# A change to a kernel

A Trainium2 kernel in Tile. Each change is traced through the code before it is run; then its result is given, and at the end why.

## The inputs

From the reference program:

~~~python
kernel_name = 'mk_gnn_resnorm_d2_gnn_r8_989f23'
~~~

The reference program's inputs, by name, type and shape:

~~~text
x: float32 [12500, 64]
src: int32 [400000]
dst: int32 [400000]
edge_attr_64: float32 [400000, 64]
L0_gnn_W1_l: float32 [64, 64]
L0_gnn_b1_l: float32 [64]
L0_gnn_W1_r: float32 [64, 64]
L0_gnn_W2_l: float32 [64, 64]
L0_gnn_b2_l: float32 [64]
L0_gnn_W2_r: float32 [64, 64]
L1_gnn_Wq: float32 [64, 64]
L1_gnn_bq: float32 [64]
L1_gnn_Wk: float32 [64, 64]
L1_gnn_bk: float32 [64]
L1_gnn_We: float32 [64, 64]
L1_gnn_be: float32 [64]
L1_gnn_Wv: float32 [64, 64]
L1_gnn_bv: float32 [64]
~~~

## The kernel

This version passes the check below. Parts that the changes do not touch are left out, as marked.

~~~python
from contextlib import ExitStack
import numpy as np
import concourse.bass as bass
import concourse.tile as tile
from concourse import mybir
from concourse._compat import with_exitstack
from concourse.bass import ds
from concourse.masks import make_identity
F32 = mybir.dt.float32
F16 = mybir.dt.float16
BF16 = mybir.dt.bfloat16
F8 = mybir.dt.float8e4
I32 = mybir.dt.int32
AF = mybir.ActivationFunctionType
ALU = mybir.AluOpType
AX = mybir.AxisListType
ET = mybir.EngineType
PSUM = bass.MemoryType.PSUM
DRAM = bass.MemoryType.DRAM
P = 128
D = 64
H = 4
DH = D // H
TPG = 25
WIN = 256
WIN_LOG2 = 8
NBB = 7
EPS = 1e-5
N_NODES = 12500
N_EDGES = 400000
NB = -(-N_NODES // P)
NT = N_EDGES // P
B1 = 44
B2 = 60
START = 3000
XB = 14
AHEAD = 400
DMAX = 5
LOWS = 8
F1 = D + 1
HEAD = 625
OVER = 375
ROWS = NT + 40
QUARTERS = [(s, min(25, NB - s)) for s in range(0, NB, 25)]
PLAN = 5
SG = 125
CUT = (12, 13)
SPAN = ((0.87, 8.0), (0.94, 8.0))
TT = 5
GW = 52
MARGIN = 1600
BACK = 256
UNIT = 16.0
HOTS = (10, 10)
WINS = (4, 3)
def edges_before(d):
    return N_EDGES * (min(d, N_NODES) / N_NODES) ** 0.5
def windows_of(block):
    best, cut = [0.0] + [1e30] * P, [None] * (P + 1)
    for a in range(P):
        for n in range(1, min(DMAX, P - a) + 1):
            m = edges_before(block * P + a + n) - edges_before(block * P + a)
            t = int(-(-(m + 5 * m ** 0.5 + 2) // P))
            cost = t * (263 + 25.5 * n)
            if best[a] + cost < best[a + n]:
                best[a + n], cut[a + n] = best[a] + cost, (a, n, t)
    found, a = [], P
    while a:
        found.append(cut[a])
        a = cut[a][0]
    return found[::-1]
class Plan:
    def __init__(self, b0, b1):
        self.blocks, pieces = [], []
        for b in range(b0, b1):
            of_block = []
            for a, n, t in windows_of(b):
                of_block.append((a, n, len(pieces), t))
                pieces += [(b * P + a, j) for j in range(t)]
            self.blocks.append(of_block)
        self.batches = []
        for q in range(0, len(pieces), P):
            part = pieces[q:q + P]
            lo = max(0, int(edges_before(part[0][0]) // P) - 16)
            hi = min(NT, int(edges_before(part[-1][0]) // P) + 17)
            head = hi + max(j for _, j in part) < HEAD
            assert head or max(lo - 1, 0) >= OVER
            self.batches.append((lo, hi - lo, any(j for _, j in part), head))
        pieces += [(N_NODES, 0)] * (-len(pieces) % P)
        self.table = np.array([[d, d * NB, 0, j, j + 1] for d, j in pieces], np.float32)
        self.table = self.table.reshape(-1, P, PLAN).transpose(1, 0, 2)
PLANS = Plan(0, B1), Plan(B1, B2)
PLAN_TABLE = np.ascontiguousarray(np.concatenate([p.table for p in PLANS], axis=1))
def first_group(block):
    return int((edges_before(block * P) - MARGIN) // (TT * P))
@with_exitstack
def tile_gnn(ctx: ExitStack, tc, x, src, dst, edge, W1l, b1l, W1r, W2l, b2l, W2r,
             Wq, bq, Wk, bk, We, be, Wv, bv, plan, out):
    nc = tc.nc
    N, E = N_NODES, N_EDGES
    assert x.shape[0] == N and src.shape[0] == E
    TS = sum(CUT)
    ES = TS * P
    assert E == SG * ES
    NP = NB * P
    TMAX = max(CUT)
# ... lines 107 to 112 left out
    G0 = first_group(B1)
    NG = NT // TT - G0
    BASE = B1 * P - BACK
    NACC = NP - BASE + GW
    dram = ctx.enter_context(tc.tile_pool(name="dram", bufs=1, space=DRAM))
    kv_tab = dram.tile([NP, 2 * D], F32, name="kv_tab")
    q_tab = dram.tile([NP + P, 3 * D], BF16, name="q_tab")
    x1_tab = dram.tile([P, NB, D], F32, name="x1_tab")
    h_tab = dram.tile([P, NB, D], F32, name="h_tab")
    t1_tab = dram.tile([NP, 3 * F1], BF16, name="t1_tab")
    t2_tab = dram.tile([NP, 3 * F1], BF16, name="t2_tab")
    head_tab = dram.tile([HEAD, 2, P], F32, name="head_tab")
    tail_tab = dram.tile([ROWS - OVER, 2, P], F32, name="tail_tab")
    f_tab = dram.tile([NT], F32, name="f_tab")
    f2_tab = dram.tile([2 * SG], F32, name="f2_tab")
    f5_tab = dram.tile([NT // TT], F32, name="f5_tab")
    a_tabs = [dram.tile([P, NB * P], F8, name=f"a_tab{b}") for b in range(B1)]
    fast = ctx.enter_context(ExitStack())
    const = fast.enter_context(tc.tile_pool(name="const", bufs=1))
    ends = fast.enter_context(tc.tile_pool(name="ends", bufs=8))
    def rows(table, b, nb):
        return table[b * P:(b + nb) * P, :].rearrange("(b p) d -> p b d", p=P)
    ident = const.tile([P, P], F32, name="ident")
    make_identity(nc, ident)
    iota = const.tile([P, P], F32, name="iota")
    nc.gpsimd.iota(iota, pattern=[[1, P]], base=0, channel_multiplier=0, allow_small_or_imprecise_dtypes=True)
    part = const.tile([P, 1], F32, name="part")
    nc.gpsimd.iota(part, pattern=[[0, 1]], base=0, channel_multiplier=1, allow_small_or_imprecise_dtypes=True)
    ones = const.tile([3, P], BF16, name="ones")
    nc.vector.memset(ones, 1.0)
    ones_col = const.tile([P, 1], F32, name="ones_col")
    nc.vector.memset(ones_col, 1.0)
    eps = const.tile([P, 1], F32, name="eps")
    nc.vector.memset(eps, EPS)
    w1 = const.tile([D + 1, 2, D], F32, name="w1")
    w2 = const.tile([D + 1, 2, D], F32, name="w2")
    wkvq = const.tile([D + 1, 3 * D], F32, name="wkvq")
    we2 = const.tile([P, P], F32, name="we2")
    be8 = const.tile([3, 8, D], BF16, name="be8")
    nc.vector.memset(we2, 0.0)
    startb = const.tile([P, SG, 2], F32, name="startb")
    start_i = const.tile([1, SG, 2], I32, name="start_i")
    rec = const.tile([P, NB], F32, name="rec")
    cnt = const.tile([P, NB], F32, name="cnt")
    raw = const.tile([P, NB], F32, name="raw")
    bad = const.tile([P, 32], F32, name="bad")
    nc.vector.memset(bad, 0.0)
    bad_i = const.tile([1, 1], I32, name="bad_i")
    def gather_rows(to, table, idx):
        nc.gpsimd.indirect_dma_start(out=to, out_offset=None, in_=table,
                                     in_offset=bass.IndirectOffsetOnAxis(ap=idx, axis=0))
    def layer_norm(work, y, nb, to, most):
        def per_row(a):
            return a[:, :nb].rearrange("p (b o) -> p b o", o=1).to_broadcast([P, nb, D])
        m = work.tile([P, most], F32, name="ln_m")
# ... lines 168 to 170 left out
        sq = work.tile([P, most, D], F32, name="ln_sq", bufs=1)
        nc.scalar.activation(sq[:, :nb, :], y, AF.Square)
        v = work.tile([P, most], F32, name="ln_v")
# ... lines 174 to 177 left out
    def per_node(r, b, nb):
        return r[:, b:b + nb].rearrange("p (b o) -> p b o", o=1).to_broadcast([P, nb, D])
    def together(*streams):
        going = [[gen, total, part, 0.0] for gen, total, part in streams]
        while going:
            first = min(going, key=lambda g: g[2][0] + g[3] / g[1] * (g[2][1] - g[2][0]))
            cost = next(first[0], None)
            if cost is None:
                going.remove(first)
            else:
                first[3] += cost
    sage = fast.enter_context(ExitStack())
    big = sage.enter_context(tc.tile_pool(name="big", bufs=1))
    node = sage.enter_context(tc.tile_pool(name="node", bufs=2))
    ps = sage.enter_context(tc.tile_pool(name="ps", bufs=1, space=PSUM))
    def misc():
        return ps.tile([P, 512], F32, name="misc", bufs=2)
    def first_destinations():
        firsts_i = prep.tile([SG, TS], I32, name="firsts_i")
        nc.sync.dma_start(firsts_i, dst.rearrange("(g t e) -> g t e", t=TS, e=P)[:, :, 0])
        firsts = prep.tile([SG, TS], F32, name="firsts")
        nc.vector.tensor_copy(firsts, firsts_i)
        nc.sync.dma_start(f_tab.rearrange("(g t) -> g t", t=TS), firsts)
        f5 = prep.tile([SG, TS // TT], F32, name="f5")
        nc.vector.tensor_copy(f5, firsts.rearrange("g (a t) -> g a t", t=TT)[:, :, 0])
        nc.sync.dma_start(f5_tab.rearrange("(g t) -> g t", t=TS // TT), f5)
        f2 = prep.tile([SG, 2], F32, name="f2")
# ... lines 205 to 207 left out
    def edges_table(k):
        size = 2 * TT * P
        at = k // HEAD % 2 * 4 * size
        by_tile = space[:SG, at:at + 4 * size].bitcast(I32).rearrange("g (i t e) -> g i t e", t=TT, e=P)
        s_k, d_k = by_tile[:, 0, :, :], by_tile[:, 1, :, :]
        for to, ends in ((s_k, src), (d_k, dst)):
            nc.sync.dma_start(to, ends[k * P:(k + HEAD) * P].rearrange("(g t e) -> g t e", t=TT, e=P))
        e_k = space[:SG, at + 2 * size:at + 4 * size].bitcast(F32).rearrange("g (t k e) -> g t k e", k=2, e=P)
        hi = e_k[:, :, 1, :].bitcast(I32)
        nc.vector.tensor_scalar(hi, s_k, 7, None, op0=ALU.arith_shift_right)
        nc.vector.tensor_scalar(s_k, s_k, P - 1, None, op0=ALU.bitwise_and)
        nc.vector.scalar_tensor_tensor(e_k[:, :, 0, :], d_k, float(NB), hi, op0=ALU.mult, op1=ALU.add)
        nc.scalar.copy(e_k[:, :, 1, :], s_k)
        if k == 0:
            nc.sync.dma_start(head_tab.rearrange("(g t) k e -> g t k e", t=TT), e_k)
        a = max(k, OVER)
        nc.sync.dma_start(tail_tab[a - OVER:k + HEAD - OVER].rearrange("(g t) k e -> g t k e", t=TT), e_k[(a - k) // TT:])
    def weights():
        ws = prep.tile([D, 8, D], F32, name="ws")
        for i, w in enumerate((W1l, W1r, W2l, W2r, Wk, Wv, Wq, We)):
            nc.scalar.dma_start(ws[:, i, :], w)
        for row, b in ((w1[D:D + 1, 1, :], b1l), (w2[D:D + 1, 1, :], b2l), (wkvq[D:D + 1, 0:D], bk),
                       (wkvq[D:D + 1, D:2 * D], bv), (wkvq[D:D + 1, 2 * D:], bq)):
            nc.scalar.dma_start(row, b.rearrange("(o d) -> o d", o=1))
        be_f = prep.tile([1, D], F32, name="be_f")
        nc.scalar.dma_start(be_f, be.rearrange("(o d) -> o d", o=1))
        be_b = prep.tile([1, 3, D], BF16, name="be_b")
        nc.vector.tensor_copy(be_b[:, 0, :], be_f)
        nc.vector.tensor_tensor(be_f, be_f, be_b[:, 0, :], ALU.subtract)
        nc.vector.tensor_copy(be_b[:, 1, :], be_f)
        nc.vector.tensor_tensor(be_b[:, 2, :], be_f, be_b[:, 1, :], ALU.subtract)
        be_3 = prep.tile([3, D], BF16, name="be_3")
        for i in range(3):
            nc.scalar.dma_start(be_3[i:i + 1, :], be_b[:, i, :])
        nc.vector.tensor_copy(be8, be_3.rearrange("k (o d) -> k o d", o=1).to_broadcast([3, 8, D]))
        wt = misc().rearrange("p (k d) -> p k d", k=8)[:D]
        for i in range(8):
            nc.tensor.transpose(wt[:, i, :], ws[:, i, :], ident[:D, :D])
        for i, to in enumerate((w1[:D, 0, :], w1[:D, 1, :], w2[:D, 0, :], w2[:D, 1, :], wkvq[:D, 0:D],
                                wkvq[:D, D:2 * D], wkvq[:D, 2 * D:], we2[:D, :D])):
            nc.vector.tensor_copy(to, wt[:, i, :])
        nc.vector.tensor_copy(we2[D:, D:], wt[:, 7, :])
    def with_ones(tile):
        nc.vector.memset(tile[:, :, D:D + 1], 1.0)
        for i in (1, 2):
            nc.vector.memset(tile[:, :, i * F1 + D:i * F1 + F1], 0.0)
        return tile
    space = big.tile([P, NB * 3 * F1], BF16, name="feats2")
    feats2 = space.rearrange("p (b k) -> p b k", b=NB)
    iota16 = big.tile([P, NB * DMAX], F16, name="iota16")
    nc.gpsimd.iota(iota16, pattern=[[1, NB * DMAX]], base=0, channel_multiplier=0,
                   allow_small_or_imprecise_dtypes=True)
    iota_l = big.tile([P, P, LOWS], BF16, name="iota_l")
    nc.vector.tensor_copy(iota_l, iota.rearrange("p (l o) -> p l o", o=1).to_broadcast([P, P, LOWS]))
    iota_w = big.tile([P, GW, TT], BF16, name="iota_w")
    nc.vector.tensor_copy(iota_w, iota[:, :GW].rearrange("p (w o) -> p w o", o=1).to_broadcast([P, GW, TT]))
    plan_sb = big.tile([P, PLAN_TABLE.shape[1], PLAN], F32, name="plan_sb")
    nc.sync.dma_start(plan_sb, plan)
    acc = big.tile([F1, NACC], F32, name="acc")
    start5 = big.tile([P, NG], F32, name="start5")
    at5 = big.tile([1, NG], I32, name="at5")
    def group_starts():
        nc.sync.dma_start(startb, f2_tab.rearrange("(o n) -> o n", o=1).to_broadcast([P, 2 * SG]))
        nc.vector.tensor_copy(start_i, startb[0:1, :, :])
        nc.sync.dma_start(start5, f5_tab[G0:].rearrange("(o n) -> o n", o=1).to_broadcast([P, NG]))
        nc.vector.tensor_scalar(at5, start5[0:1, :], float(BASE), 0.0, op0=ALU.subtract, op1=ALU.max)
        nc.vector.tensor_reduce(bad[0:1, 5:6], start5[0:1, :], AX.X, ALU.min)
        nc.vector.tensor_scalar(bad[0:1, 5:6], bad[0:1, 5:6], float(BASE), None, op0=ALU.is_lt)
    def pieces_of(pl, b, k):
        lo, n, more, head = pl.batches[b]
        table, base = (head_tab, 0) if head else (tail_tab, OVER)
        first = work.tile([P, 160], F32, name="first")
        nc.sync.dma_start(first[:, :n], f_tab[lo:lo + n].rearrange("(o n) -> o n", o=1).to_broadcast([P, n]))
        count = work.tile([P, 1], F32, name="count")
        nc.vector.tensor_scalar(first[:, :n], first[:, :n], plan_sb[:, k, 0:1], None, op0=ALU.is_lt, op1=ALU.add,
                                accum_out=count)
        nc.vector.tensor_scalar(count, count, float(lo - 1 - base), 0.0, op0=ALU.add, op1=ALU.max)
        idx = work.tile([P, 3], I32, name="idx")
        nc.vector.tensor_scalar(idx, plan_sb[:, k, 2:5], count, None, op0=ALU.add)
        tables = [work.tile([P, 2, P], F32, name=f"rows{i}", bufs=1 if i == 0 else 2) for i in range(not more, 3)]
        for i, to in enumerate(tables):
            i += not more
            gather_rows(to.rearrange("p k e -> p (k e)"), table.rearrange("t k e -> t (k e)"), idx[:, i:i + 1])
        at = work.tile([P, 1], F32, name="at")
        nc.vector.tensor_scalar(first[:, :P], tables[0][:, 0, :], plan_sb[:, k, 1:2], None,
                                op0=ALU.is_lt, op1=ALU.add, accum_out=at)
        past = work.tile([P, P], I32, name="past")
        nc.vector.tensor_scalar(past, iota, at, None, op0=ALU.is_lt)
        for i in range(2):
            nc.vector.copy_predicated(tables[-2][:, i, :], past, tables[-1][:, i, :])
        nc.vector.tensor_scalar(tables[-2][:, 0, :], tables[-2][:, 0, :], plan_sb[:, k, 1:2], None, op0=ALU.subtract)
        turned = misc()[:, :2 * P].rearrange("p (k e) -> p k e", k=2)
        for i in range(2):
            nc.tensor.transpose(turned[:, i, :], tables[-2][:, i, :], ident)
        place = work.tile([P, P], F32, name="place", bufs=3)
        nc.scalar.copy(place, turned[:, 0, :])
        low = work.tile([P, P], BF16, name="low_bits", bufs=3)
        nc.scalar.copy(low, turned[:, 1, :])
        return place, low
    def cost_of(window):
        return window[3] * (263 + 25.5 * window[1])
    def build(pl, b0, k0, keep, products):
        columns = [pieces_of(pl, 0, k0), pieces_of(pl, 1, k0 + 1)]
        before = None
        for b, of_block in enumerate(pl.blocks):
            A = work.tile([P, NB, P], F8, name="A", bufs=2)
            whole, done = sum(map(cost_of, of_block)), 0.0
            for window in of_block:
                a, n, q0, t = window
                with tc.high_priority(offset=AHEAD):
                    win = pw.tile([P, 512], F32, name="win", bufs=WINS[not keep])[:, :NB * n]
                    for j in range(t):
                        batch, col = divmod(q0 + j, P)
                        if col == 0 and batch + 2 < len(pl.batches):
                            columns.append(pieces_of(pl, batch + 2, k0 + batch + 2))
                        place, bits = columns[batch]
                        if col % LOWS == 0:
                            low = work.tile([P, P, LOWS], BF16, name="low")
                            nc.vector.tensor_tensor(
                                low, iota_l, bits[:, col:col + LOWS].rearrange("p (o c) -> p o c", o=1)
                                .to_broadcast([P, P, LOWS]), ALU.is_equal)
                        hot = side.tile([P, NB * DMAX], BF16, name="hot", bufs=HOTS[not keep])[:, :NB * n]
                        nc.vector.tensor_scalar(hot, iota16[:, :NB * n], place[:, col:col + 1], None, op0=ALU.is_equal)
                        nc.tensor.matmul(win, low[:, :, col % LOWS], hot, start=(j == 0), stop=(j == t - 1))
                    nc.scalar.mul(A[:, :, a:a + n], win.rearrange("p (d b) -> p b d", b=NB), UNIT, saturate=True)
                done += cost_of(window)
                if before:
                    before(done / whole)
                    while keep and kept and done / whole >= kept[0][0]:
                        keep(b - 1, last, *kept.pop(0)[1])
                yield cost_of(window)
            before = products.begin(b0 + b, A)
            last, kept = A, [(i / 4, q) for i, q in enumerate(QUARTERS)]
        before(1.0)
        while keep and kept:
            keep(b, last, *kept.pop(0)[1])
    def edges_of(g, n):
        s_t = node.tile([P, n, TT], I32, name="s_t")
        d_t = node.tile([P, n, TT], BF16, name="d_t")
        for ends in (src, dst):
            by_tile = node.tile([P, P], I32, name="by_tile", bufs=1)[:n * TT, :]
            a = (G0 + g) * TT
            nc.sync.dma_start(by_tile, ends.rearrange("(t e) -> t e", e=P)[a:a + n * TT, :])
            by_f = node.tile([P, P], F32, name="by_f", bufs=1)[:n * TT, :]
            nc.scalar.copy(by_f, by_tile)
            turned = misc()[:, :n * TT]
            nc.tensor.transpose(turned, by_f, ident[:n * TT, :n * TT])
            turned = turned.rearrange("p (g t) -> p g t", t=TT)
            if ends is src:
                nc.scalar.copy(s_t, turned)
            else:
                nc.vector.tensor_tensor(
                    d_t, turned,
                    start5[:, g:g + n].rearrange("p (g o) -> p g o", o=1).to_broadcast([P, n, TT]), ALU.subtract)
        return g, s_t, d_t
    def sum_up(g, table, ends):
        g0, s_t, d_t = ends
        msg = work.tile([P, TT, 3 * F1], BF16, name="msg", bufs=4)
        for t in range(TT):
            gather_rows(msg[:, t, :], table, s_t[:, g - g0, t:t + 1])
        hot = work.tile([P, GW, TT], BF16, name="t_hot")
        nc.vector.tensor_tensor(hot, iota_w, d_t[:, g - g0:g - g0 + 1, :].to_broadcast([P, GW, TT]), ALU.is_equal)
        sums = ps.tile([P, GW], F32, name="sums")[:F1, :]
        for t in range(TT):
            for i in range(3):
                nc.tensor.matmul(sums, msg[:, t, i * F1:(i + 1) * F1], hot[:, :, t],
                                 start=(t + i == 0), stop=(t == TT - 1 and i == 2))
        at = nc.values_load(at5[0:1, g:g + 1], engines=[ET.DVE], min_val=0, max_val=NP - BASE,
                            skip_runtime_bounds_check_because="a node, from BASE")
        into = acc[:, ds(at, GW)]
        nc.vector.tensor_tensor(into, into, sums, ALU.add)
    def gathered(block, table, then, engine, first_ends=None):
        todo = [(b, min(4, NB - b)) for b in range(block, NB, 4)]
        g0 = first_group(block) - G0
        ends = [first_ends or edges_of(g0, min(25, NG - g0))]
        engine.memset(acc, 0.0)
        for g in range(g0, NG):
            if (g - g0) % 25 == 5 and g + 20 < NG:
                ends.append(edges_of(g + 20, min(25, NG - g - 20)))
            sum_up(g, table, ends[(g - g0) // 25])
            yield 1
            done = (g + 1 + G0) * TT * P - MARGIN
            while todo and (g == NG - 1 or edges_before((todo[0][0] + todo[0][1]) * P) < min(done, N_EDGES - MARGIN)):
                of_gathered(*todo.pop(0), then)
    def parts(y, to, left=None):
        nb = y.shape[1]
        if left is None:
            left = node.tile([P, 4, D], F32, name="left")[:, :nb, :]
        nc.scalar.copy(to[:, :, 0, :], y)
        nc.vector.tensor_tensor(left, y, to[:, :, 0, :], ALU.subtract)
        nc.scalar.copy(to[:, :, 1, :], left)
        nc.vector.tensor_tensor(to[:, :, 2, :], left, to[:, :, 1, :], ALU.subtract)
    turned_rows = [big.tile([D + 1, 4 * P], F32, name=f"turned{i}") for i in range(2)]
# ... lines 401 to 403 left out
    def to_columns(a, nb, to=None):
        turned = misc()[:D, :]
        for i in range(nb):
            nc.tensor.transpose(turned[:, i * P:(i + 1) * P], a[:, i, :], ident)
        if to is None:
            to = turned_rows[turn[0] % 2]
            turn[0] += 1
        nc.scalar.copy(to[:D, :nb * P], turned[:, :nb * P])
        return to
    def by_part(a):
        return a.rearrange("p b (k d) -> p b k d", k=3)[:, :, :, :D]
    def load_x(to, b, nb):
        full = min(nb, N // P - b)
        if full:
            nc.sync.dma_start(to[:, :full, :], rows(x, b, full))
        if full < nb:
            nc.vector.memset(to[:, full, :], 0.0)
            nc.sync.dma_start(to[:N % P, full, :], x[N - N % P:, :])
    def left_right(b, nb, sums, unit, own, w):
        mean = node.tile([P, 4, D], F32, name="mean", bufs=1)[:, :nb, :]
        nc.vector.scalar_tensor_tensor(mean, sums[:, :, :D], 1.0 / unit, per_node(rec, b, nb), op0=ALU.mult, op1=ALU.mult)
        left = to_columns(mean, nb, node.tile([D, 4 * P], F32, name="left_columns", bufs=1))
        right = to_columns(own, nb)
        both = misc().rearrange("p (b d) -> p b d", d=D)[:, :nb, :]
        for i in range(nb):
            nc.tensor.matmul(both[:, i, :], right[:, i * P:(i + 1) * P], w[:, 1, :], start=True, stop=False)
            nc.tensor.matmul(both[:, i, :], left[:, i * P:(i + 1) * P], w[:D, 0, :], start=False, stop=True)
        return both
    def first_features():
        x_all = space[:, :2 * NB * D].bitcast(F32).rearrange("p (b d) -> p b d", d=D)
        left = space[:, 2 * NB * D:2 * (NB + 3 * XB) * D].bitcast(F32).rearrange("p (i b d) -> p i b d", b=XB, d=D)
        for b in range(0, NB, XB):
            load_x(x_all[:, b:b + XB, :], b, XB)
        for i, b in enumerate(range(0, NB, XB)):
            to = feats1[:, b:b + XB, :]
            parts(x_all[:, b:b + XB, :], by_part(to), left[:, i % 3, :, :])
            nc.sync.dma_start(rows(t1_tab, b, XB), to)
    def first_layer(b, nb, sums, unit):
        x_b = node.tile([P, 4, D], F32, name="x_b", bufs=3)[:, :nb, :]
# ... lines 443 to 447 left out
        h = node.tile([P, 4, D], F32, name="h")[:, :nb, :]
# ... lines 449 to 453 left out
    def second_layer(b, nb, sums, unit):
        x_b = node.tile([P, 4, D], F32, name="x_b", bufs=3)[:, :nb, :]
        load_x(x_b, b, nb)
        h = node.tile([P, 4, D], F32, name="h")[:, :nb, :]
# ... lines 458 to 460 left out
        y = node2.tile([P, 4, D], F32, name="y")[:, :nb, :]
        nc.vector.tensor_tensor(y, both, x_b, ALU.add)
        o = node2.tile([P, 4, D], F32, name="o")[:, :nb, :]
# ... lines 464 to 466 left out
        kv = node2.tile([P, 4, 2 * D], F32, name="kv")[:, :nb, :]
        q = node2.tile([P, 4, D], F32, name="q")[:, :nb, :]
        qp = node2.tile([P, 4, 3, D], BF16, name="qp")[:, :nb, :, :]
        for i in range(0, nb, 2):
            n = min(2, nb - i)
            kvq = misc()[:, :6 * D].rearrange("p (b d) -> p b d", d=3 * D)
            for j in range(n):
# ... lines 474 to 478 left out
        nc.sync.dma_start(rows(q_tab, b, nb), qp.rearrange("p b k d -> p b (k d)"))
    def of_gathered(b, nb, then):
        sums = misc()[:, :4 * F1].rearrange("p (b d) -> p b d", d=F1)[:, :nb, :]
        for i in range(nb):
            a = (b + i) * P - BASE
            nc.tensor.transpose(sums[:, i, :], acc[:, a:a + P], ident[:F1, :F1])
        then(b, nb, sums, 1.0)
    class Products:
        def __init__(self, feats, then):
            self.feats, self.then, self.aggs, self.sums = feats, then, {}, {}
        def begin(self, b, A, s0=0):
            if b // 2 not in self.aggs:
                self.aggs[b // 2] = pw.tile([P, 2, 3 * F1], F32, name="agg", bufs=5 - WINS[self.then is second_layer]), []
            agg, there = self.aggs[b // 2]
            done = [0]
            def up_to(part):
                while done[0] < part * A.shape[1]:
                    s = s0 + done[0]
                    nc.tensor.matmul(agg[:, b % 2, :], A[:, done[0], :], self.feats[:, s, :],
                                     start=(s == 0), stop=(s == NB - 1))
                    done[0] += 1
                    if s == NB - 1:
                        there.append(b)
                        if len(there) == 2:
                            self.collect(b - b % 2, agg)
            return up_to
        def collect(self, b, agg):
            if b // 4 not in self.sums:
                self.sums[b // 4] = node.tile([P, 4, F1], F32, name="sums4"), []
            sums, there = self.sums[b // 4]
            nc.vector.tensor_reduce(sums[:, b % 4:b % 4 + 2, :], agg.rearrange("p b (k d) -> p b d k", k=3),
                                    AX.X, ALU.add)
            there.append(b)
            if len(there) == 2:
                self.then(b - b % 4, 4, sums, UNIT)
    def again(products):
        for b in range(B1):
            for s, n in QUARTERS:
                A = side.tile([P, QUARTERS[0][1], P], F8, name="A2", bufs=5)[:, :n, :]
                nc.sync.dma_start(A, a_tabs[b].rearrange("p (s d) -> p s d", d=P)[:, s:s + n, :])
                products.begin(b, A, s)(1.0)
                yield 1
    def keep(b, A, s, n):
        nc.sync.dma_start(a_tabs[b][:, s * P:(s + n) * P], A[:, s:s + n, :].rearrange("p b d -> p (b d)"))
    def whole_cost(pl):
        return sum(cost_of(w) for b in pl.blocks for w in b)
    work = sage.enter_context(tc.tile_pool(name="work", bufs=2))
    with tc.tile_pool(name="side1", bufs=1) as side, tc.tile_pool(name="prep", bufs=1) as prep, \
            tc.tile_pool(name="pw1", bufs=1, space=PSUM) as pw:
        feats1 = with_ones(side.tile([P, NB, 3 * F1], BF16, name="feats1"))
        with tc.high_priority(offset=START):
            first_destinations()
            edges_table(0)
            group_starts()
            ends1 = edges_of(0, 25)
            first_features()
        none = prep.tile([ROWS - NT, 2, P], F32, name="none")
        nc.gpsimd.memset(none, float(NB * NP))
        nc.sync.dma_start(tail_tab[NT - OVER:], none)
        for k in range(HEAD, NT, HEAD):
            edges_table(k)
        with_ones(feats2)
        weights()
        together((build(PLANS[0], 0, 0, keep, Products(feats1, first_layer)), whole_cost(PLANS[0]), (0, 1)),
                 (gathered(B1, t1_tab, first_layer, nc.gpsimd, ends1), NG, (0, 1)))
    total = node.tile([P, 1], F32, name="total")
# ... lines 545 to 548 left out
    for col, block in ((3, B1), (4, B2)):
        e = first_group(block) * TT * P - 1
        last_d = node.tile([1, 1], I32, name="last_d")
        nc.sync.dma_start(last_d, dst[e:e + 1].rearrange("(o e) -> o e", o=1))
        nc.vector.tensor_scalar(bad[0:1, col:col + 1], last_d, float(block * P), None, op0=ALU.is_ge)
    zero = node.tile([P, 3 * D], BF16, name="zero", bufs=1)
    nc.vector.memset(zero, 0.0)
    nc.sync.dma_start(q_tab[NP:, :], zero)
    products = Products(feats2, second_layer)
    side = sage.enter_context(tc.tile_pool(name="side2", bufs=1))
    node2 = sage.enter_context(tc.tile_pool(name="node2", bufs=2))
    pw = sage.enter_context(tc.tile_pool(name="pw2", bufs=1, space=PSUM))
    together((build(PLANS[1], B1, len(PLANS[0].batches), None, products), whole_cost(PLANS[1]), (0, 1)),
             (again(products), B1 * len(QUARTERS), (0, 1)),
             (gathered(B2, t2_tab, second_layer, nc.vector), NT // TT - first_group(B2), (0, 1)))
# ... lines 564 to 566 left out
    big = fast.enter_context(tc.tile_pool(name="attn_big", bufs=1))
    acc = big.tile([D, NP + P], F32, name="acc_a")
    startp = big.tile([P, SG, 2], F32, name="startp")
    nc.vector.tensor_scalar(startp, startb, part, None, op0=ALU.add)
    nc.vector.memset(acc, 0.0)
    def one_hot(pool, group, drel):
        i, e0, c, T, W = group
        hot = pool.tile([P, TMAX * P], F32, name="hot", bufs=2)[:, :T * W].rearrange("p (t w) -> p t w", w=W)
        d = drel.rearrange("p (t o) -> p t o", o=1)
        nc.vector.tensor_tensor(hot, iota[:, :W].rearrange("p (o w) -> p o w", o=1).to_broadcast([P, T, W]),
                                d.to_broadcast([P, T, W]), ALU.is_equal)
        return hot
    def start_of(group, engine):
        i = group[0]
        return nc.values_load(start_i.rearrange("o g j -> o (g j)")[0:1, i:i + 1], engines=[engine],
                              min_val=0, max_val=N - 1,
                              skip_runtime_bounds_check_because="a destination is one of the N nodes")
    def window_sums(ps, group, msg, hot):
        i, e0, c, T, W = group
        sums = ps.tile([D, P], F32, name="sums", bufs=2)[:, :W]
        for t in range(T):
            nc.tensor.matmul(sums, msg[:, t, :], hot[:, t, :], start=(t == 0), stop=(t == T - 1))
        into = acc[:, ds(start_of(group, ET.DVE), W)]
        nc.vector.tensor_tensor(into, into, sums, ALU.add)
    def attend(work, ps, group, got):
        i, e0, c, T, W = group
        kv, ea, hotT, qw = got
        prod = work.tile([P, TMAX, D], F32, name="prod", bufs=2)
        for a in range(0, T, 8):
            n = min(8, T - a)
            turned = ps.tile([P, 512], F32, name="turned", bufs=2).rearrange("p (t e) -> p t e", e=P)
            eaT = work.tile([P, 4, P], F32, name="eaT", bufs=2)
            ee = ps.tile([P, 8, D], F32, name="ee", bufs=2)
            qe = ps.tile([P, 8, D], F32, name="qe", bufs=2)
# ... lines 601 to 619 left out
        score = work.tile([P, TMAX * H], F32, name="score", bufs=2)[:, :T * H]
# ... lines 621 to 623 left out
        msg = work.tile([P, TMAX, D], F32, name="msg", bufs=2)
# ... lines 625 to 629 left out
    def finish(work, ps, b, nb):
        back = ps.tile([P, 512], F32, name="turned", bufs=2).rearrange("p (b d) -> p b d", d=D)
        for i in range(nb):
            nc.tensor.transpose(back[:, i, :], acc[:, (b + i) * P:(b + i + 1) * P], ident[:D, :D])
        y = work.tile([P, 7, D], F32, name="y", bufs=2)[:, :nb, :]
        nc.sync.dma_start(y, x1_tab[:, b:b + nb, :])
        nc.vector.tensor_tensor(y, y, back[:, :nb, :], ALU.add)
        o = work.tile([P, 7, D], F32, name="o", bufs=2)
# ... lines 638 to 643 left out
    with tc.tile_pool(name="attn_work", bufs=3) as work, \
            tc.tile_pool(name="attn_ps", bufs=1, space=PSUM) as ps:
        before, col = None, 9
        final = [(b, min(7, NB - b)) for b in range(0, NB, 7)]
        for group in groups:
            i, e0, c, T, W = group
            s_i = ends.tile([P, TMAX], I32, name="s_i")[:, :T]
            nc.sync.dma_start(s_i, src[e0:e0 + T * P].rearrange("(p t) -> p t", p=P))
            d_i = ends.tile([P, TMAX], I32, name="d_i")[:, :T]
            nc.sync.dma_start(d_i, dst[e0:e0 + T * P].rearrange("(p t) -> p t", p=P))
            drel = work.tile([P, TMAX], F32, name="drel")[:, :T]
            nc.vector.tensor_scalar(drel, d_i, startb.rearrange("p g j -> p (g j)")[:, i:i + 1], None, op0=ALU.subtract)
            kv = work.tile([P, TMAX, 2 * D], F32, name="kv", bufs=4)
            for t in range(T):
                gather_rows(kv[:, t, :], kv_tab, s_i[:, t:t + 1])
            ea = work.tile([P, TMAX, D], F32, name="ea")
            nc.sync.dma_start(ea[:, :T, :], edge[e0:e0 + T * P, :].rearrange("(p t) d -> p t d", p=P))
            d_row = work.tile([P, TMAX * P], I32, name="d_row", bufs=2)[:W, :T * P]
            nc.sync.dma_start(d_row, dst[e0:e0 + T * P].rearrange("(o e) -> o e", o=1).to_broadcast([W, T * P]))
            qw = work.tile([P, 3 * D], BF16, name="qw")[:W, :]
            nc.sync.dma_start(qw, q_tab[ds(start_of(group, ET.SP), W), :])
            hotT = work.tile([P, TMAX * P], BF16, name="hotT", bufs=2)[:W, :T * P]
# ... lines 666 to 679 left out
        for b, nb in final:
            finish(work, ps, b, nb)
        dst_a = dst.rearrange("(g e) -> g e", e=ES)
        for k in range(0, ES, ES // 4):
            d_a = work.tile([SG, ES // 4 + 1], I32, name="d_a")
# ... lines 685 to 690 left out
            wrong = work.tile([SG, ES // 4], F32, name="wrong", bufs=1)
            nc.vector.tensor_tensor(wrong, d_a[:, :ES // 4], d_a[:, 1:], ALU.is_gt)
            nc.vector.tensor_reduce(bad[:SG, 28 + 4 * k // ES:29 + 4 * k // ES], wrong, AX.X, ALU.max)
        span = work.tile([SG, 4], F32, name="span")
        last = work.tile([SG, 4], I32, name="last")
# ... lines 696 to 703 left out
        one = work.tile([P, 1], F32, name="one")
        nc.vector.tensor_reduce(one, bad, AX.X, ALU.max)
        turned = ps.tile([P, 512], F32, name="turned", bufs=2)[0:1, :P]
        nc.tensor.transpose(turned, one, ident)
        bad_f = work.tile([1, 1], F32, name="bad_f")
# ... lines 709 to 716 left out
def general_gnn(ctx: ExitStack, tc, x, src, dst, edge, W1l, b1l, W1r, W2l, b2l, W2r,
             Wq, bq, Wk, bk, We, be, Wv, bv, out):
    nc = tc.nc
    N = x.shape[0]
    E = src.shape[0]
    NG = E // (P * TPG)
    assert E == NG * P * TPG and NG <= P
    NB = -(-N // P)
    NP = NB * P
    NACC = NP + WIN
    batches = [(b, min(NBB, NB - b)) for b in range(0, NB, NBB)]
# ... lines 728 to 730 left out
    const = ctx.enter_context(tc.tile_pool(name="g_const", bufs=1))
    big = ctx.enter_context(tc.tile_pool(name="g_big", bufs=1))
    dram = ctx.enter_context(tc.tile_pool(name="g_dram", bufs=1, space=DRAM))
    h_tab = dram.tile([NP, D], F32, name="g_h_tab")
    kv_tab = dram.tile([NP, 2 * D], F32, name="g_kv_tab")
    q_tab = dram.tile([NP, D], F32, name="g_q_tab")
    def rows(table, b, nb):
        return table[b * P:(b + nb) * P, :].rearrange("(b p) d -> p b d", p=P)
    ident = const.tile([P, P], F32, name="ident")
    make_identity(nc, ident)
    iota_i = const.tile([P, WIN], I32, name="iota_i")
    nc.gpsimd.iota(iota_i, pattern=[[1, WIN]], base=0, channel_multiplier=0)
    iota = const.tile([P, WIN], F32, name="iota")
    nc.vector.tensor_copy(iota, iota_i)
    ones = const.tile([1, P], F32, name="ones")
    nc.vector.memset(ones, 1.0)
    eps = const.tile([P, 1], F32, name="eps")
    nc.vector.memset(eps, EPS)
    w1l = const.tile([D + 1, D + 1], F32, name="w1l")
    w1r = const.tile([D + 1, D], F32, name="w1r")
    w2l = const.tile([D, D], F32, name="w2l")
    w2r = const.tile([D + 1, D], F32, name="w2r")
    wkvq = const.tile([D + 1, 3 * D], F32, name="wkvq")
    we2 = const.tile([P, P], F32, name="we2")
    be8 = const.tile([1, 8, D], F32, name="be8")
# ... lines 756 to 758 left out
    startb = const.tile([P, NG], F32, name="startb")
    start_i = const.tile([1, NG], I32, name="start_i")
    more_i = const.tile([1, NG], I32, name="more_i")
    any_i = const.tile([1, 1], I32, name="any_i")
    rec = const.tile([P, NB], F32, name="rec")
    acc = big.tile([D + 1, NACC], F32, name="acc")
    x_sb = big.tile([P, NB, D], F32, name="x_sb")
    with tc.tile_pool(name="g_prep", bufs=1) as prep, \
            tc.tile_pool(name="g_prep_ps", bufs=1, space=PSUM) as pps:
        d_i = prep.tile([P, NG, TPG], I32, name="d_i")
        nc.sync.dma_start(d_i, dst_g.rearrange("g p t -> p g t"))
        ws = prep.tile([D, 8, D], F32, name="ws")
# ... lines 771 to 777 left out
        wt = pps.tile([D, 8, D], F32, name="wt")
# ... lines 779 to 784 left out
        d_f = prep.tile([P, NG, TPG], F32, name="d_f")
        nc.vector.tensor_copy(d_f, d_i)
        lo = prep.tile([P, NG], F32, name="lo")
        hi = prep.tile([P, NG], F32, name="hi")
        nc.vector.tensor_reduce(lo, d_f, AX.X, ALU.min)
        nc.vector.tensor_reduce(hi, d_f, AX.X, ALU.max)
        ends = []
        for part, op in ((lo, ALU.min), (hi, ALU.max)):
            turned = pps.tile([NG, P], F32, name=f"turned_{op.name}")
            nc.tensor.transpose(turned, part, ident)
            col = prep.tile([NG, 1], F32, name=f"col_{op.name}")
            nc.vector.tensor_reduce(col, turned, AX.X, op)
            spread = prep.tile([NG, P], F32, name=f"spread_{op.name}")
            nc.vector.tensor_copy(spread, col.to_broadcast([NG, P]))
            end = pps.tile([P, NG], F32, name=f"end_{op.name}")
# ... lines 800 to 803 left out
        span = prep.tile([1, NG], I32, name="span")
        nc.vector.tensor_sub(span, ends[1][0:1, :], startb[0:1, :])
        nc.vector.tensor_scalar(more_i, span, WIN_LOG2, None, op0=ALU.arith_shift_right)
        more_f = prep.tile([1, NG], F32, name="more_f")
        nc.vector.tensor_copy(more_f, more_i)
        any_f = prep.tile([1, 1], F32, name="any_f")
        nc.vector.tensor_reduce(any_f, more_f, AX.X, ALU.max)
        nc.vector.tensor_copy(any_i, any_f)
    def window_sums(pools, msg, width, dst_rel, start):
        work, ps = pools
        sums = ps.tile([D + 1, WIN], F32, name="sums", bufs=2)
        for t in range(TPG):
            hot = work.tile([P, WIN], F32, name="hot", bufs=6)
            nc.vector.tensor_scalar(hot, iota, dst_rel[:, t:t + 1], None, op0=ALU.is_equal)
            nc.tensor.matmul(sums[:width, :], msg[:, t, :width], hot, start=(t == 0), stop=(t == TPG - 1))
        into = acc[:width, ds(start, WIN)]
        nc.vector.tensor_tensor(into, into, sums[:width, :], ALU.add)
    def relative(make, dst_i, g):
        dst_rel = make([P, TPG], F32, name="dst_rel")
        nc.vector.tensor_scalar(dst_rel, dst_i, startb[:, ds(g, 1)], None, op0=ALU.subtract)
        return dst_rel
    def start_of(g, engines):
        return nc.values_load(start_i[0:1, ds(g, 1)], engines=engines, min_val=0, max_val=N - 1,
                              skip_runtime_bounds_check_because="a destination is one of the N nodes")
    def edge_sums(name, width, load, gather, messages, work_bufs):
        nc.vector.memset(acc[:, :NACC // 2], 0.0)
        nc.gpsimd.memset(acc[:, NACC // 2:], 0.0)
        with tc.tile_pool(name=f"g_{name}_work", bufs=work_bufs) as work, \
                tc.tile_pool(name=f"g_{name}_ps", bufs=1, space=PSUM) as ps, \
                tc.tile_pool(name=f"g_{name}_pipe", bufs=1) as pipe_pool:
            pools = work, ps
            def compute(pipe, g, got):
                msg, dst_rel = messages(pools, got)
                window_sums(pools, msg, width, dst_rel, start_of(g, [ET.DVE]))
# ... lines 838 to 843 left out
        with tc.If(left > 0):
            with tc.tile_pool(name=f"g_{name}_more", bufs=1) as work, \
                    tc.tile_pool(name=f"g_{name}_more_ps", bufs=1, space=PSUM) as ps:
                pools = work, ps
                with tc.For_i(0, NG, 1) as g:
# ... lines 849 to 853 left out
                    with tc.For_i(0, more, 1) as w:
# ... lines 855 to 857 left out
                        window_sums(pools, msg, width, dst_rel, at)
    def gather_rows(to, table, idx, t):
        nc.gpsimd.indirect_dma_start(
            out=to, out_offset=None, in_=table,
            in_offset=bass.IndirectOffsetOnAxis(ap=idx[:, t:t + 1], axis=0))
    def load_ends(make, g):
        si = make([P, TPG], I32, name="si")
        di = make([P, TPG], I32, name="di")
        nc.sync.dma_start(si, src_g[ds(g, 1)].rearrange("o p t -> (o p) t"))
        nc.sync.dma_start(di, dst_g[ds(g, 1)].rearrange("o p t -> (o p) t"))
        return si, di
    def sage_sums(name, table, counted):
        def gather(make, g, got):
            si, di = got
            msg = make([P, TPG, D + 1], F32, name="msg")
            if counted:
                nc.vector.memset(msg[:, :, D:], 1.0)
            for t in range(TPG):
                gather_rows(msg[:, t, :D], table, si, t)
            return msg, relative(make, di, g)
        edge_sums(name, D + counted, load_ends, gather, lambda pools, got: got, 2)
    def to_rows(tr, fT, b, nb, a):
        turned = tr.tile([D, NBB * P], F32, name="turned")
        for i in range(nb):
            nc.tensor.transpose(turned[:, i * P:(i + 1) * P], a[:, i, :], ident)
        nc.scalar.copy(fT[:D, b * P:(b + nb) * P], turned[:, :nb * P])
    def layer_norm(work, y, nb, to):
        def per_row(a):
            return a[:, :nb].rearrange("p (b o) -> p b o", o=1).to_broadcast([P, nb, D])
        m = work.tile([P, NBB], F32, name="ln_m")
# ... lines 888 to 890 left out
        sq = work.tile([P, NBB, D], F32, name="ln_sq")
        nc.scalar.activation(sq[:, :nb, :], y, AF.Square)
        v = work.tile([P, NBB], F32, name="ln_v")
# ... lines 894 to 897 left out
    with tc.tile_pool(name="g_feat", bufs=1) as feat:
        fT = feat.tile([D + 1, NP], F32, name="fT")
        nc.vector.memset(fT[D:D + 1, :], 1.0)
        with tc.tile_pool(name="g_x_ps", bufs=2, space=PSUM) as tr:
# ... lines 902 to 910 left out
        with tc.tile_pool(name="g_u1", bufs=3) as work, \
                tc.tile_pool(name="g_u1_ps", bufs=2, space=PSUM) as ps:
            for b, nb in batches:
                left = ps.tile([P, NBB, D + 1], F32, name="left")
                right = ps.tile([P, NBB, D], F32, name="right")
# ... lines 916 to 922 left out
                h = work.tile([P, NBB, D], F32, name="h")[:, :nb, :]
# ... lines 924 to 930 left out
        with tc.tile_pool(name="g_u2", bufs=2) as work, \
                tc.tile_pool(name="g_u2_ps", bufs=1, space=PSUM) as ps:
            for b, nb in batches:
                left = ps.tile([P, NBB, D], F32, name="left")
                right = ps.tile([P, NBB, D], F32, name="right")
# ... lines 936 to 940 left out
                y = work.tile([P, NBB, D], F32, name="y")[:, :nb, :]
# ... lines 942 to 948 left out
                kv = work.tile([P, NBB, 2 * D], F32, name="kv")
                q = work.tile([P, NBB, D], F32, name="q")
                for i in range(0, nb, 2):
                    n = min(2, nb - i)
                    kvq = ps.tile([P, 2, 3 * D], F32, name="kvq", bufs=2)
# ... lines 954 to 960 left out
    def gather_kvq(make, g, got):
        si, di = got
        ea = make([P, TPG, D], F32, name="ea")
        nc.sync.dma_start(ea, edge_g[ds(g, 1)].rearrange("o p t d -> (o p) t d"))
        kv = make([P, TPG, 2 * D], F32, name="kv")
        q = make([P, TPG, D], F32, name="q")
        for t in range(TPG):
            gather_rows(kv[:, t, :], kv_tab, si, t)
            gather_rows(q[:, t, :], q_tab, di, t)
        return kv, q, ea, relative(make, di, g)
    def attend(pools, got):
        work, ps = pools
        kv, q, ea, dst_rel = got
        prod = work.tile([P, TPG, D], F32, name="prod", bufs=1)
        nc.vector.tensor_tensor(prod, kv[:, :, :D], q, ALU.mult)
        for c in range(0, TPG, 8):
            n = min(8, TPG - c)
            turned = ps.tile([P, 4, P], F32, name="turned", bufs=2)
            eaT = work.tile([P, 4, P], F32, name="eaT", bufs=2)
            ee = ps.tile([P, 8, D], F32, name="ee", bufs=2)
# ... lines 981 to 990 left out
        score = work.tile([P, TPG * H], F32, name="score")
# ... lines 992 to 994 left out
        msg = work.tile([P, TPG, D], F32, name="msg", bufs=1)
# ... lines 996 to 1001 left out
    with tc.tile_pool(name="g_u3", bufs=3) as work, tc.tile_pool(name="g_u3_ps", bufs=2, space=PSUM) as ps:
        for b, nb in batches:
            back = ps.tile([P, NBB, D], F32, name="back")
            for i in range(nb):
                nc.tensor.transpose(back[:, i, :], acc[:D, (b + i) * P:(b + i + 1) * P], ident[:D, :D])
            y = work.tile([P, NBB, D], F32, name="y")[:, :nb, :]
            nc.vector.tensor_tensor(y, x_sb[:, b:b + nb, :], back[:, :nb, :], ALU.add)
            o = work.tile([P, NBB, D], F32, name="o")
# ... lines 1010 to 1015 left out
_INS = ["x", "src", "dst", "edge_attr_64", "L0_gnn_W1_l", "L0_gnn_b1_l", "L0_gnn_W1_r", "L0_gnn_W2_l",
        "L0_gnn_b2_l", "L0_gnn_W2_r", "L1_gnn_Wq", "L1_gnn_bq", "L1_gnn_Wk", "L1_gnn_bk", "L1_gnn_We",
        "L1_gnn_be", "L1_gnn_Wv", "L1_gnn_bv"]
def kernel(**inputs):
# ... lines 1020 to 1026 left out
    for name in _INS:
        a = _np.ascontiguousarray(inputs[name])
        arrays[f"in_{name}_dram"] = a
        args.append(nc.dram_tensor(f"in_{name}_dram", a.shape, _mybir.dt.from_np(a.dtype), kind="ExternalInput").ap())
    arrays["plan_dram"] = PLAN_TABLE
    args.append(nc.dram_tensor("plan_dram", PLAN_TABLE.shape, _mybir.dt.from_np(PLAN_TABLE.dtype), kind="ExternalInput").ap())
    out = nc.dram_tensor("out_0_dram", inputs["x"].shape, _mybir.dt.float32, kind="ExternalOutput").ap()
# ... lines 1034 to 1038 left out
~~~

## The check

Each version is built for the chip and then run in the instruction-level simulator with its race detector on. The run must end, and the outputs must be finite and agree with the reference within bounds. A version can fail by a data race, a semaphore race, a deadlock, NaN or inf, wrong values, a read of memory that it has not written, or a refusal by the build. The simulator fills memory that was never written with NaN and refuses most reads of bytes that still belong to an earlier tile. Tile gives a tile its slot at its first write; tiles of one tag take their slots in the order in which the code first writes them, while other ready work may be reordered; a deadlock over slots is found when the kernel is built.

## Change 1, to the kernel above

~~~diff
--- before.py
+++ after.py
@@ -30,8 +30,8 @@
 N_EDGES = 400000
 NB = -(-N_NODES // P)
 NT = N_EDGES // P
-B1 = 44
-B2 = 60
+B1 = 42
+B2 = 62
 START = 3000
 XB = 14
 AHEAD = 400
@@ -49,19 +49,24 @@
 TT = 5
 GW = 52
 MARGIN = 1600
+SIGMAS = 4.6
+DENSE = (0, 0.98)
 BACK = 256
 UNIT = 16.0
 HOTS = (10, 10)
 WINS = (4, 3)
 def edges_before(d):
     return N_EDGES * (min(d, N_NODES) / N_NODES) ** 0.5
+def past(block):
+    e = edges_before(block * P)
+    return e + 6 * (e * (1 - e / N_EDGES)) ** 0.5 + P
 def windows_of(block):
     best, cut = [0.0] + [1e30] * P, [None] * (P + 1)
     for a in range(P):
         for n in range(1, min(DMAX, P - a) + 1):
             m = edges_before(block * P + a + n) - edges_before(block * P + a)
-            t = int(-(-(m + 5 * m ** 0.5 + 2) // P))
-            cost = t * (263 + 25.5 * n)
+            t = int(-(-(m + SIGMAS * m ** 0.5 + 2) // P))
+            cost = t * (216 + 46 * n)
             if best[a] + cost < best[a + n]:
                 best[a + n], cut[a + n] = best[a] + cost, (a, n, t)
     found, a = [], P
@@ -305,7 +310,7 @@
         nc.scalar.copy(low, turned[:, 1, :])
         return place, low
     def cost_of(window):
-        return window[3] * (263 + 25.5 * window[1])
+        return window[3] * (216 + 46 * window[1])
     def build(pl, b0, k0, keep, products):
         columns = [pieces_of(pl, 0, k0), pieces_of(pl, 1, k0 + 1)]
         before = None
@@ -376,18 +381,17 @@
                             skip_runtime_bounds_check_because="a node, from BASE")
         into = acc[:, ds(at, GW)]
         nc.vector.tensor_tensor(into, into, sums, ALU.add)
-    def gathered(block, table, then, engine, first_ends=None):
+    def gathered(block, table, then, first_ends=None):
         todo = [(b, min(4, NB - b)) for b in range(block, NB, 4)]
         g0 = first_group(block) - G0
         ends = [first_ends or edges_of(g0, min(25, NG - g0))]
-        engine.memset(acc, 0.0)
+        nc.gpsimd.memset(acc, 0.0)
         for g in range(g0, NG):
             if (g - g0) % 25 == 5 and g + 20 < NG:
                 ends.append(edges_of(g + 20, min(25, NG - g - 20)))
             sum_up(g, table, ends[(g - g0) // 25])
             yield 1
-            done = (g + 1 + G0) * TT * P - MARGIN
-            while todo and (g == NG - 1 or edges_before((todo[0][0] + todo[0][1]) * P) < min(done, N_EDGES - MARGIN)):
+            while todo and (g == NG - 1 or past(todo[0][0] + todo[0][1]) <= (g + 1 + G0) * TT * P):
                 of_gathered(*todo.pop(0), then)
     def parts(y, to, left=None):
         nb = y.shape[1]
@@ -484,8 +488,8 @@
             nc.tensor.transpose(sums[:, i, :], acc[:, a:a + P], ident[:F1, :F1])
         then(b, nb, sums, 1.0)
     class Products:
-        def __init__(self, feats, then):
-            self.feats, self.then, self.aggs, self.sums = feats, then, {}, {}
+        def __init__(self, feats, then, end):
+            self.feats, self.then, self.end, self.aggs, self.sums = feats, then, end, {}, {}
         def begin(self, b, A, s0=0):
             if b // 2 not in self.aggs:
                 self.aggs[b // 2] = pw.tile([P, 2, 3 * F1], F32, name="agg", bufs=5 - WINS[self.then is second_layer]), []
@@ -509,8 +513,9 @@
             nc.vector.tensor_reduce(sums[:, b % 4:b % 4 + 2, :], agg.rearrange("p b (k d) -> p b d k", k=3),
                                     AX.X, ALU.add)
             there.append(b)
-            if len(there) == 2:
-                self.then(b - b % 4, 4, sums, UNIT)
+            b, nb = b - b % 4, min(4, self.end - (b - b % 4))
+            if len(there) == nb // 2:
+                self.then(b, nb, sums[:, :nb, :], UNIT)
     def again(products):
         for b in range(B1):
             for s, n in QUARTERS:
@@ -539,8 +544,8 @@
             edges_table(k)
         with_ones(feats2)
         weights()
-        together((build(PLANS[0], 0, 0, keep, Products(feats1, first_layer)), whole_cost(PLANS[0]), (0, 1)),
-                 (gathered(B1, t1_tab, first_layer, nc.gpsimd, ends1), NG, (0, 1)))
+        together((build(PLANS[0], 0, 0, keep, Products(feats1, first_layer, B1)), whole_cost(PLANS[0]), DENSE),
+                 (gathered(B1, t1_tab, first_layer, ends1), NG, (0, 1)))
     total = node.tile([P, 1], F32, name="total")
     nc.vector.tensor_reduce(total, cnt, AX.X, ALU.add)
     all_ps = misc()[0:1, 0:1]
@@ -554,13 +559,13 @@
     zero = node.tile([P, 3 * D], BF16, name="zero", bufs=1)
     nc.vector.memset(zero, 0.0)
     nc.sync.dma_start(q_tab[NP:, :], zero)
-    products = Products(feats2, second_layer)
+    products = Products(feats2, second_layer, B2)
     side = sage.enter_context(tc.tile_pool(name="side2", bufs=1))
     node2 = sage.enter_context(tc.tile_pool(name="node2", bufs=2))
     pw = sage.enter_context(tc.tile_pool(name="pw2", bufs=1, space=PSUM))
-    together((build(PLANS[1], B1, len(PLANS[0].batches), None, products), whole_cost(PLANS[1]), (0, 1)),
-             (again(products), B1 * len(QUARTERS), (0, 1)),
-             (gathered(B2, t2_tab, second_layer, nc.vector), NT // TT - first_group(B2), (0, 1)))
+    together((build(PLANS[1], B1, len(PLANS[0].batches), None, products), whole_cost(PLANS[1]), DENSE),
+             (again(products), B1 * len(QUARTERS), DENSE),
+             (gathered(B2, t2_tab, second_layer), NT // TT - first_group(B2), (0, 1)))
     nc.vector.tensor_tensor(raw, raw, cnt, ALU.not_equal)
     nc.vector.tensor_reduce(bad[:, 8:9], raw, AX.X, ALU.max)
     sage.close()
~~~

### Trace

1. The hunks in order.
   - `B1` goes 44→42 and `B2` 60→62. This touches `PLANS`, `a_tabs`, `BASE`, `NACC`, `G0`, `NG` and the block loops that use `B1` or `B2`.
   - `SIGMAS`, `DENSE` and module function `past` are new. `windows_of` uses 4.6 sigma and cost `t*(216+46n)`. `cost_of` matches it.
   - `gathered` loses `engine`, the memset is on gpsimd, and the release test uses `past`.
   - `Products` gains `end`, and `collect` derives `nb` from it. Tags touched include `sums4`, `agg` and, through `then`, `mean`.
   - The `together` calls pass `DENSE` and the new arguments.

2. Does `past` collide with `past = work.tile(...)`? That name is local to `pieces_of`, and `gathered` assigns none, so on the printed lines the module function is reached. At block 98, `min(d, N_NODES)` gives e=400000, a zero root and 400128. That never meets 400000, and `g == NG - 1` drains the tail.

3. Shapes. BASE = 42*128-256 = 5120 and NACC = 12544-5120+52 = 7476. The last transpose reads columns 7296..7423, inside. edges_before(5376) is about 262322, so G0 = 260722//640 = 407 and NG = 218. `acc` grows by 1024 bytes per partition, and `start5` and `at5` by 40 each. The total cannot be formed because lines of `first_layer` and `layer_norm` are left out, so nothing printed shows a refusal for space.

4. Batches against `first` of width 160. Node 0 expects 3578 edges, and 3578+275+2 gives 31 tiles. Dense nodes get windows of few nodes, and fill stays below about 0.9. The first batch starts at lo=0. Later batches span at most roughly 115 tiles plus 33, below 160. The `head` assertion holds: a batch reaching row 625 starts well past row 376.

5. The memset of `acc` in the second pass moves to gpsimd. `acc` is SBUF, so that is legal, and Tile orders it against the earlier transposes and later adds.

6. `collect` in the first pass, end=42. Pair 0 gives nb=4 and waits for two pairs. Pair 40 gives nb=min(4,2)=2, `len(there)==1`, and calls `then(40, 2, sums[:, :2, :])`. Only written columns are read. All 42 blocks are covered, and `gathered(42)` takes the rest.

7. `collect` in the second pass, end=62. Pair 60 gives nb=2 and fires alone. Key 10 holds pairs 40 and 42. Pair 42 comes from `build` and pair 40 from `again`. Previously B1=44 was a multiple of 4, so no key mixed the streams. How long does key 10 hold its `sums4` slot? The tag has two slots (`node` has bufs=2).

8. Timing of `again`: 42*4 = 168 units. The first pair of key k is collected at (16k+7)/168 and its second at (16k+15)/168. Key 0 runs .042–.089, key 5 runs .518–.565, key 7 runs .708–.756, and pair 40 comes at 167/168.

9. Timing of `build`. At 24 edges per node three nodes fit one tile (73+39+2=114), so blocks 42..56 cost about 42*354+308 = 15176. Four nodes fit once the rate is below about 21, from node 7278, so blocks 57..61 cost 32*400 = 12800. The total is about 291500. A pair's last product is issued at the end of the following block, because `before` runs one block late. Pair 42 is collected at about .155, 44 at .259, 46 at .363, 48 at .467, 50 at .572, 52 at .676, 54 at .779, 56 at .867 and 58 at .955. Both streams are scaled by the same `DENSE`, so these fractions compare directly.

10. Key 10 is therefore first written at .155 and cannot be read by `then` until .994. One of two `sums4` slots is held nearly throughout, while both streams continue to need one each. Does the remaining slot suffice? Key 11 (.259–.363) meets key 2 (.232–.280). Key 11 waits, pair 10's `agg` is already live since 40/168=.238, and `then` of key 2 comes first, so it drains. Key 3 (.327–.375) waits for key 11, whose `then` at .363 precedes key 3's. No cycle there.

11. Key 13 (pairs 52 and 54) is first written at .676 and its `then` is issued at .779. Key 7 lies wholly inside, .708 to .756. Its first write is `nc.vector.tensor_reduce(sums[:, b % 4:b % 4 + 2, :], ...)`. Slots are held by key 10 and key 13, so key 7 needs key 13 released.

12. Could scheduling run key 13's `then` earlier? Its reader is `mean = node.tile([P, 4, D], F32, name="mean", bufs=1)` followed by `scalar_tensor_tensor(mean, sums[:, :, :D], ...)`. `left_right` is shared and its printed body reads `sums` there. The call sites inside `second_layer` are left out, but `sums` reaches the layer only as that aggregate. Tiles of tag `mean` are first written in code order, so key 7's `mean` precedes key 13's. Key 7's `mean` needs its sums, those need a slot, the slot needs key 13's read, and that read is behind key 7's `mean`. The cycle is closed. Key 10 cannot open it: pair 40's `agg` comes in tag order after `again`'s earlier pairs, which back up behind key 7.

13. Is this sensitive to the cost estimate? Margins for key 7 inside key 13 are about .032 and .023, several windows wide. Key 5 inside key 12 (.467–.572) is a second case with a smaller margin, .006, and key 9 (.899–.946) inside key 14 (.867–.955) a third. A small error in block 56 leaves at least key 13's case standing.

14. Remaining places. The `agg` tag has 5-3=2 slots in this pass. Pair 28's accumulator stuck behind key 7 tightens the same knot. Looser windows could only overfill by chance; the `bad` flags look meant for that, but their deciding lines are left out. `place` with three buffers still covers batches k to k+2. The `past` margin of six sigma is about 1800 edges mid-range, comparable to the old 1600.

15. Weighing: data arithmetic for the odd pair of blocks is right, and no stray read was found. The fault is slot lifetime: key 10 straddles the two streams and pins one of two `sums4` buffers while keys of `build` enclose keys of `again`. That order is fixed in the code, so the build should find the deadlock before any value is computed.

Verdict before the run: it deadlocks (chance of passing: 10 in 100).

### Result

The version deadlocked.

~~~text
DeadlockException: Deadlock detected!
Tile s_i_49803 (needed by I-49804, InstDMACopy from kernel.py::656) is waiting for a slot of tag 's_i' (without tag= or offset=, a tile's tag is its name) of pool 'ends' (bufs=8); all of that tag's slots are held by s_i_48629, s_i_48756, s_i_48909, s_i_49054, s_i_49207, s_i_49352, s_i_49505, s_i_49650.
Tile d_i_49805 (needed by I-49806, InstDMACopy from kernel.py::658) is waiting for a slot of tag 'd_i' (without tag= or offset=, a tile's tag is its name) of pool 'ends' (bufs=8); all of that tag's slots are held by d_i_48631, d_i_48758, d_i_48911, d_i_49056, d_i_49209, d_i_49354, d_i_49507, d_i_49652.
Tile by_tile_45133 (needed by I-45134, InstDMACopy from kernel.py::355) is waiting for a slot of tag 'by_tile' (without tag= or offset=, a tile's tag is its name) of pool 'node' (bufs=1); all of that tag's slots are held by by_tile_41786.
Tile by_f_41788 (needed by I-41789, InstTensorCopy from kernel.py::357) is waiting for a slot of tag 'by_f' (without tag= or offset=, a tile's tag is its name) of pool 'node' (bufs=1); all of that tag's slots are held by by_f_41781.
Tile sums4_39751 (needed by I-39752, InstTensorReduce from kernel.py::513) is waiting for a slot of tag 'sums4' (without tag= or offset=, a tile's tag is its name) of pool 'node' (bufs=2); all of that tag's slots are held by sums4_33437, sums4_38901.
Tile h_41709 (needed by I-41710, InstDMACopy from kernel.py::462) is waiting for a slot of tag 'h' (without tag= or offset=, a tile's tag is its name) of pool 'node' (bufs=2); all of that tag's slots are held by h_40605, h_40749.
Tile x_b_42347 (needed by I-42348, InstDMACopy from kernel.py::422) is waiting for a slot of tag 'x_b' (without tag= or offset=, a tile's tag is its name) of pool 'node' (bufs=3); all of that tag's slots are held by x_b_40603, x_b_40747, x_b_41707.
[cut]
~~~

## Trying a fix

Steps 10 to 12 found it: `sums4_39751` waits at line 513 while `sums4_33437` and `sums4_38901` hold both slots. `B1 = 42` splits key 10 of `collect` between streams. The repair must start groups afresh at `B1`; a third slot would cost space. The message is cut.

~~~diff
--- before.py
+++ after.py
@@ -508,11 +508,14 @@
             return up_to
         def collect(self, b, agg):
-            if b // 4 not in self.sums:
-                self.sums[b // 4] = node.tile([P, 4, F1], F32, name="sums4"), []
-            sums, there = self.sums[b // 4]
-            nc.vector.tensor_reduce(sums[:, b % 4:b % 4 + 2, :], agg.rearrange("p b (k d) -> p b d k", k=3),
+            origin, end = (0, B1) if b < B1 else (B1, self.end)
+            at = (b - origin) % 4
+            b -= at
+            if b not in self.sums:
+                self.sums[b] = node.tile([P, 4, F1], F32, name="sums4"), []
+            sums, there = self.sums[b]
+            nc.vector.tensor_reduce(sums[:, at:at + 2, :], agg.rearrange("p b (k d) -> p b d k", k=3),
                                     AX.X, ALU.add)
-            there.append(b)
-            b, nb = b - b % 4, min(4, self.end - (b - b % 4))
+            there.append(b + at)
+            nb = min(4, end - b)
             if len(there) == nb // 2:
                 self.then(b, nb, sums[:, :nb, :], UNIT)
~~~

Blocks 40 and 41 now close a group of two inside `again`, and 42 to 61 form five groups of four inside `build`. Each stream holds at most one open `sums4` tile, so two slots suffice in code order, with no added space. The other waits shown look like followers. Risks are a left-out line that assumes groups at multiples of four, and window overflow at 4.6 sigma; `gathered(42)` already starts off such multiples. Chance of passing: 83 in 100.

The patched version passed the check.

The run confirms that two `sums4` slots suffice once groups restart at `B1`, with values in bounds; the patched version was not run on a chip. The patch cures the fault for the check and keeps `B1 = 42`, `B2 = 62` and `DENSE`. `bufs=3` on the `sums4` tile is another place to try, at 1040 more bytes per partition before padding; no run tried it.

## Why change 1 failed

The rule comes from the code and the message: tiles of one tag take their slots in the code's order, and each stays live until its last access, here a read. Two interleaved streams are sure to fit in two `sums4` slots while each has at most one group open. With key 10 pinning one slot, a group of `build` that encloses a group of `again` takes the other, and its reader stands in code order behind the reader of the group that waits. Before the change `B1 = 44`, a multiple of 4, kept every group of four blocks within one stream, so no group outlived its own stream's turn.

On a chip. The build stops while the instructions are being ordered, so no program exists and nothing reaches a chip.

The trace in hindsight. Steps 6, 7, 9 and 10 decide the case and hold: the odd pair is summed rightly, and key 10 pins a slot. Recounting gives G0 = 407, NG = 218 and the same fractions. Step 11 worked the case of key 7 inside key 13, while step 13 listed key 5 inside key 12 as a second case. That one comes earlier in the code, so it is likely what stopped the build; its margin at the closing end is about .006 of the pass. Step 12 leans on the left-out call sites in `second_layer`, and its `mean` link is not in the printed part of the message. The patched version passed, which settles the space question of step 3 and, for the check's inputs, leaves the overfill doubt of step 14 without a wrong value.

To carry over. When a split point between interleaved generators moves, check that it is a multiple of the grouping used for shared accumulators, or restart the grouping there. A group fed by both streams holds its slot across both, so count live tiles against `bufs`.
